# A change to a kernel

A Trainium2 kernel in raw Bass. Each change is traced through the code before it is run; then its result is given, and at the end why.

## The inputs

From the reference program:

~~~python
kernel_name = 'mk_decoder_preln_d2_seqx_r8_962f89'
~~~

The reference program's inputs, by name, type and shape:

~~~text
x: float32 [16, 64, 128]
ctx_1024: float32 [16, 64, 128]
mask_Bx1x1xS2_fk0: float32 [16, 1, 1, 64]
L0_attn_Wq: float32 [128, 128]
L0_attn_Wk: float32 [32, 128]
L0_attn_Wv: float32 [32, 128]
L0_attn_Wp: float32 [128, 128]
L0_attn_q_gain: float32 [16]
L0_xattn_Wq: float32 [128, 128]
L0_xattn_bq: float32 [128]
L0_xattn_Wk: float32 [128, 128]
L0_xattn_bk: float32 [128]
L0_xattn_Wv: float32 [128, 128]
L0_xattn_bv: float32 [128]
L0_xattn_Wo: float32 [128, 128]
L0_xattn_bo: float32 [128]
L0_ffn_gate_w: float32 [128, 8]
L0_ffn_w1: float32 [8, 128, 512]
L0_ffn_w2: float32 [8, 512, 128]
L0_ffn_w3: float32 [8, 128, 512]
L1_attn_Wqk_w: float32 [256, 128]
L1_attn_Wqk_b: float32 [256]
L1_attn_Wv_w: float32 [128, 128]
L1_attn_Wv_b: float32 [128]
L1_attn_Wn_w: float32 [16, 128]
L1_attn_Wn_b: float32 [16]
L1_attn_Wo_w: float32 [128, 128]
L1_attn_Wo_b: float32 [128]
L1_ffn_w1: float32 [128, 512]
L1_ffn_b1: float32 [512]
L1_ffn_w2: float32 [512, 128]
L1_ffn_b2: float32 [128]
~~~

## The kernel

This version passes the check below. Parts that the changes do not touch are left out, as marked.

~~~python
from contextlib import ExitStack
import numpy as np
import concourse.bass as bass
from concourse import mybir
F32 = mybir.dt.float32
BF16 = mybir.dt.bfloat16
I32 = mybir.dt.int32
ALU = mybir.AluOpType
ACT = mybir.ActivationFunctionType
X = mybir.AxisListType.X
P = 128
D = 128
BATCH, SEQ = 16, 64
NT = BATCH * SEQ // P
NQ = NT // 2
H, HD, NG, NR = 16, 8, 4, 4
E, F, FC = 8, 512, 4
# ... lines 18 to 20 left out
MAGIC = 1.5 * 2.0 ** 23
MAGIC64 = 64.0 * MAGIC
LN_EPS = 1e-5
RMS_EPS = float(np.finfo(np.float32).eps)
AUG = HD + 1
# ... lines 26 to 29 left out
DEEP = 4
# ... lines 31 to 42 left out
JOBS = [(j[0], int(j[1])) for j in (
# ... lines 44 to 60 left out
def stages():
    st = {}
    def add(name, i, engine, cost, after, bank=None, emptied_by=()):
        st[name, i] = (engine, cost, [a for a in after if a and a[1] >= 0], bank, emptied_by)
    where = {j: n for n, j in enumerate(JOBS)}
    a_jobs, d_jobs = ([n for n, (L, _) in enumerate(JOBS) if L == k] for k in "AD")
    for n, (L, t) in enumerate(JOBS):
        def before(name, n=n):
            return name, n - DEEP
        A, masked = L == "A", L != "D"
# ... lines 71 to 97 left out
        add("scores", n, "tensor", {"A": 1.34, "B": 0.8, "D": 1.05}[L],
            [("take", n), A and ("tabs", 0), L == "B" and ("krows", 0)], "Sp", [("shift", n)])
        add("shift", n, "vector", 1.33 if masked else 1.25, [("scores", n), before("values"), before("maxT")])
        if masked:
            add("maxT", n, "tensor", 0.22, [("shift", n)], "Mp", [("qadd", n)])
            add("qadd", n, "vector", 0.45, [("maxT", n)])
# ... lines 104 to 110 stand in the diff
            add("swap", n, "tensor", 0.15, [("ymax", n)], "Mp", [("yq", n)])
            add("yq", n, "vector", 0.55, [("swap", n)])
# ... lines 113 to 119 stand in the diff
        add("tk", i, "tensor", 1.6, [("textin", i // 2 * 2), ("textin", i // 2 * 2 + 1), ("params", 0)], f"FU{i % 2}", [("tkin", i)])
        add("tkin", i, "scalar", 2.84, [("tk", i)])
        add("tv", i, "tensor", 0.45, [("textin", i), ("params", 0)], "Mp", [("tvin", i)])
        add("tvin", i, "vector", 0.45, [("tv", i)])
# ... lines 124 to 133 left out
        add("text", i, "tensor", 0.25, [], "Mp", [("textin", i)])
# ... lines 135 to 142 left out
        add("pT", q, "tensor", 0.22, [("pnorm", q)], "Qp", [("pTin", q)])
# ... lines 144 to 174 left out
    for p in range(NQ):
# ... lines 176 to 184 left out
        add("got", p, "tensor", 0.45, [("pickin", p)], "Op", [("gadd", p)])
        add("gadd", p, "vector", 1.45, [("got", p)])
        add("zpow", p, "pool", 0.72, [("gadd", p)])
        add("znorm", p, "vector", 0.62, [("zpow", p), ("gT", p)])
        add("zT", p, "tensor", 0.22, [("znorm", p)], "Qp", [("zTin", p)])
# ... lines 190 to 196 stand in the diff
            add(f"hq{k}", p, "scalar", 0.6, [(f"blend{k}", p), ("zout", p - 1), k == 1 and ("hq0", p)])
        add("zout", p, "tensor", 1.85, [("hq0", p), ("hq1", p), ("params", 0)], "Mp", [("finish", p)])
# ... lines 199 to 210 left out
    for s, (_, _, after, _, _) in st.items():
# ... lines 212 to 233 left out
    for s, (_, _, _, bank, emptied_by) in st.items():
# ... lines 235 to 267 left out
def build(nc, d, out):
    ctx = ExitStack()
    with ctx:
        def sb(name, shape, dt=F32):
            return ctx.enter_context(nc.sbuf_tensor(name, shape, dt))
        def sem(name):
            return ctx.enter_context(nc.semaphore(name))
# ... lines 275 to 283 left out
        text = sb("text", [P, NT, D])
# ... lines 285 to 288 left out
        ident, emask, emask8 = const(P), const(4), const(8)
# ... lines 290 to 296 left out
        params = sb("params", [P, d["params"].shape[1]])
        param = carve(params)
        w_out, b_out = {}, {}
        w_q, w_k, w_v, b_q, b_k, b_v = {}, {}, {}, {}, {}, {}
        for L, n, c in (("B", D, 2), ("D", D + H, 1)):
# ... lines 302 to 308 left out
        ones = sb("ones", [P, P])
        ones_b = sb("ones_b", [P, P], BF16)
# ... lines 311 to 317 stand in the diff
        cgain, sgain = sb("cgain", [P, 20, HD]), sb("sgain", [P, 20, HD])
        e20, ginv = sb("e20", [P, 20]), sb("ginv", [P, 4, 1])
# ... lines 320 to 326 stand in the diff
        rstd = sb("rstd", [P, NT])
        norms, xnorm = sb("norms", [P, NT]), sb("xnorm", [P, NT])
        text_sum = sb("text_sum", [P, NT])
        minus_half, half_ = sb("minus_half", [P, 20]), sb("half", [P, 20])
        small = sb("small", [P, 4])
        xn = sb("xn", [P, DEEP, D])
        xint = sb("xint", [P, DEEP, D])
        gam = sb("gam", [P, 4, 1])
# ... lines 335 to 341 stand in the diff
        e_of = sb("e_of", [P, 4, 20])
        qn, m1, m2 = (sb(n, [P, 20, HD]) for n in ("qn", "m1", "m2"))
# ... lines 344 to 350 stand in the diff
        rden = sb("rden", [P, H])
        nexp = sb("nexp", [P, 4, H])
        y = sb("y", [P, DEEP, H, HD])
        yint = sb("yint", [P, DEEP, D])
        ygam = sb("ygam", [P, DEEP, 2])
        ymax, ybig = sb("ymax", [P, DEEP, 2]), sb("ybig", [P, 2])
        yinv = sb("yinv", [P, DEEP, 2])
        yT = sb("yT", [P, DEEP, P])
        yintT = sb("yintT", [P, DEEP, P], BF16)
        qt = sb("qt", [P, D])
        xall = sb("xall", [P, NT, D])
        xallT = sb("xallT", [P, 2, 2, P])
        xg = sb("xg", [P, WB, D])
        xgT = sb("xgT", [P, 2, P])
# ... lines 365 to 370 stand in the diff
                return [sb(f"{name}{g}", shape(SIZE[g], UNITS_OF[g]), dt) for g in range(NGRP)]
            shapes = [shape(n, u) for n, u in zip(SIZE, UNITS_OF)]
            flat = sb(name, [P, max(int(np.prod(i[1:])) for i in shapes)], dt)
# ... lines 374 to 384 left out
        mult = by_group("mult", lambda n, _: [P, 2, n], shared=False)
# ... lines 386 to 393 left out
        tab = by_group("tab", lambda _, u: [P, 2, u], I32, shared=False)
        xz = sb("xz", [P, 2, D])
        xzT = sb("xzT", [P, 2, P])
        sim, sim2 = sb("sim", [P, 2, 64]), sb("sim2", [P, 2, 64])
# ... lines 398 to 407 stand in the diff
        e4 = sb("e4", [P, 2])
        Sp = ctx.enter_context(nc.psum_tensor("Sp", [P, 1024], F32))
        FU = ctx.enter_context(nc.psum_tensor("FU", [P, 2, 512], F32))
        Qp = ctx.enter_context(nc.psum_tensor("Qp", [P, 512], F32))
        OA = ctx.enter_context(nc.psum_tensor("OA", [P, 2, 512], F32))
        Op, AC = OA[:, 0, :], OA[:, 1, :]
        Mp = ctx.enter_context(nc.psum_tensor("Mp", [P, 512], F32))
        dma_x, dma_text, dma_const, dma_param_a, dma_param = (sem(n) for n in (
            "x_loaded", "text_loaded", "consts_loaded", "params_a_loaded", "params_loaded"))
        w_loaded, xg_loaded, y_stored = ([sem(f"{n}{i}") for i in range(WB)] for n in ("w_loaded", "xg_loaded", "y_stored"))
# ... lines 418 to 424 stand in the diff
        tsum_ready, tnorm_ready, tn_ready = sem("tsum_ready"), sem("tnorm_ready"), sem("tn_ready")
        mask_ready, rows_masked = sem("mask_ready"), sem("rows_masked")
        mask_loaded, tk_mm, tk_in, tv_mm, tv_in = (sem(n) for n in ("mask_loaded", "tk_mm", "tk_in", "tv_mm", "tv_in"))
        text_mm, text_in, tn_mm, tn_in = sem("text_mm"), sem("text_in"), sem("tn_mm"), sem("tn_in")
        S = {n: sem("S_" + n) for n in (
            "var_ready rstd_ready xn_ready e_ready x_whole y_whole y_scaled xT_mm xT_in proj_mm projv_mm turn_mm took scores_mm shifted maxT_mm q_shifted again_mm "
            "exps_ready pv_mm normed quantised yT_mm yT_in out_mm x_updated ymax_ready swap_mm swap_in biased qkv_in rms_ready rms_in rotated added n_in").split()}
        C = {n: sem("C_" + n) for n in "var_ready rstd_ready xn_ready xT_mm xT_in logits_mm lg_in hot_ready rank_mm rank_took slot_ready "
             "tab_ready home_ready z_ready zexp_ready mult_ready xgT_mm xgT_in gu_mm u_in gated h_ready down_mm y_saved x_updated".split()}
        G = {n: sem("G_" + n) for n in "var_ready powers_ready xn_ready xT_mm xT_in sim_mm pick_ready pickT_mm pickT_in got_mm x_updated".split()}
        Z = {n: sem("Z_" + n) for n in "b1_ready var_ready rstd_ready xn_ready xT_mm xT_in h_mm h_in node_ready gelu_ready blended hq_ready out_mm fin".split()}
        kind = [L for L, _ in JOBS]
        tile = [t for _, t in JOBS]
        order = plan()
        def nth(n, kinds):
# ... lines 440 to 446 stand in the diff
            sp.dma_start(params_a[:, :], d["params_a"]).then_inc(dma_param_a, 16)
            sp.dma_start(text[:, :, :], d["ctx"].rearrange("(t p) n -> p t n", p=P)).then_inc(dma_text, 16)
            sp.dma_start(params[:, :], d["params"]).then_inc(dma_param, 16)
            sp.dma_start(mask8[:, :], d["mask"]).then_inc(mask_loaded, 16)
            sp.wait_ge(presets, PRESETS)
            for g in range(NGRP):
                sp.dma_start(d["xg"][g].rearrange("(p c r) n -> p c (r n)", p=P, c=2 * max(SIZE)),
                             zeros[:, :].unsqueeze(1).to_broadcast([P, 2 * max(SIZE), 512])).then_inc(cleared, 16)
# ... lines 455 to 473 left out
            def mask_rows(_):
                sp.wait_ge(mask_ready, 1)
                sp.wait_ge(tk_in, 4)
                for e in range(4):
                    for c in range(2):
                        sp.dma_start(keyT[16 * e + HD:P:64, c, e, :], mask8[e:8:4, :]).then_inc(rows_masked, 16)
# ... lines 480 to 482 left out
            for p in range(NQ):
                sp.wait_ge(Z["fin"], p + 1)
                sp.dma_start(out.rearrange("(t p) n -> p t n", p=P)[:, 2 * p:2 * p + 2, :],
                             x[:, 2 * p:2 * p + 2, :]).then_inc(stored, 16)
# ... lines 487 to 503 stand in the diff
                pool.wait_ge(C["gated"], u + 1)
                pool.wait_ge(C["u_in"], u + 1)
                nc.gpsimd.tensor_tensor(hh[:, u % NB, :], hh[:, u % NB, :], uu[:, u % NB, :], ALU.mult)\
# ... lines 507 to 516 left out
            def scatter(i):
# ... lines 518 to 521 left out
                pool.wait_ge(cleared, 16 * NGRP)
                nc.gpsimd.indirect_dma_start(d["xg"][g], bass.IndirectOffsetOnAxis(slot[g][:, k, t - FIRST[g]:t - FIRST[g] + 1], 0),
                                             xall[:, t, :], None).then_inc(scattered[g], 16)
            def gather(i):
# ... lines 526 to 528 left out
                pool.wait_ge(S["again_mm"], 2 * NT)
# ... lines 530 to 538 left out
            def text_norms(_):
                pool.wait_ge(tsum_ready, 1)
                power(norms[:, :], text_sum[:, :], half_).then_inc(tnorm_ready, 1)
# ... lines 542 to 550 left out
            def rstd_last(p):
                tt = slice(2 * p, 2 * p + 2)
                pool.wait_ge(Z["var_ready"], p + 1)
                power(rstd[:, tt], powed[:, 0, tt], minus_half).then_inc(Z["rstd_ready"], 1)
# ... lines 555 to 559 left out
        def _(pe):
            mm, tr = nc.tensor.matmul, nc.tensor.transpose
            reader = {}
            def fill(bank, *readers):
                for r in reader.get(bank, ()):
                    pe.wait_ge(*r)
                reader[bank] = readers
            pe.wait_ge(presets, PRESETS)
            pe.wait_ge(wabs_ready, 4)
            fill("Mp", (alpha_ready, 1))
            mm(Mp[:, 0:4], ones[:, :], wabs[:, :], start=True, stop=True).then_inc(alpha_mm, 1)
# ... lines 571 to 591 left out
            def turn_rows(u):
                pe.wait_ge(xg_loaded[u % WB], 16 * (u // WB + 1))
                fill("Mp", (C["xgT_in"], u + 1))
                tr(Mp[:, 0:P], xg[:, u % WB, :], ident).then_inc(C["xgT_mm"], 1)
# ... lines 596 to 608 left out
            def turn_x(n):
                fill("Mp", (S["xT_in"], n + 1))
                pe.wait_ge(S["xn_ready"], n + 1)
                if kind[n] == "A":
                    pe.wait_ge(S["x_whole"], nth(n, "A") + 1)
# ... lines 614 to 617 left out
            def project(n):
                L, b = kind[n], n % DEEP
                pe.wait_ge(S["xT_in"], n + 1)
                if L == "A":
                    pe.wait_ge(tern_ready, 1)
                    fill("Mp", (S["qkv_in"], nth(n, "A") + 1))
                    mm(Mp[:, 0:192], xintT[:, b, :], tern[:, 0:192], start=True, stop=True).then_inc(S["proj_mm"], 1)
# ... lines 625 to 627 left out
                if L == "D":
                    mm(Qp[:, 0:P], w_q[L], xnT[:, b, :], start=True, stop=True)
                    mm(Qp[:, P:2 * P], w_k[L], xnT[:, b, :], start=True, stop=True).then_inc(S["proj_mm"], 1)
                    return
                for c in range(2):
                    ins = mm(Qp[:, c * P:c * P + P], w_q[L][:, c * P:c * P + P], xnT[:, b, :], start=True, stop=True)
                ins.then_inc(S["proj_mm"], 1)
# ... lines 635 to 644 stand in the diff
                fill(f"FU{c}", (tk_in, i + 1))
                pe.wait_ge(text_in, 2 * half + 2)
                pe.wait_ge(dma_param, 16)
                mm(FU[:, c, :], w_k["B"][:, c * P:c * P + P],
# ... lines 649 to 656 left out
            def turn(n):
                b = n % DEEP
                fill("Qp", (S["took"], n + 1))
                pe.wait_ge(S["rotated"], nth(n, "A") + 1)
# ... lines 661 to 695 left out
            def scores(n):
                L = kind[n]
# ... lines 698 to 713 left out
            def scores_again(n):
                i = nth(n, "AB")
                for c in range(2):
                    fill(f"FU{c}", (S["exps_ready"], i + 1))
                if kind[n] == "A":
                    masked_out(FU, causalT_b)
                pe.wait_ge(S["q_shifted"], i + 1)
                by_key(n, FU, kind[n] != "A").then_inc(S["again_mm"], 1)
# ... lines 722 to 728 stand in the diff
                else:
                    pe.wait_ge(S["exps_ready"], nth(n, "AB") + 1)
                if L == "A":
# ... lines 732 to 746 stand in the diff
            def swap_max(n):
                i, b = nth(n, "A"), n % DEEP
                fill("Mp", (S["swap_in"], i + 1))
                pe.wait_ge(S["ymax_ready"], i + 1)
                for a in range(2):
                    ins = mm(Mp[64 * a:64 * a + 64, 0:2], ident[:, 64 - 64 * a:128 - 64 * a], ymax[:, b, :], start=True, stop=True)
                ins.then_inc(S["swap_mm"], 1)
            def turn_y(n):
                b = n % DEEP
                bank, name = out_bank(n)
# ... lines 757 to 766 stand in the diff
                bank, name = out_bank(n)
                fill(name, (S["x_updated"], n + 1))
                pe.wait_ge(S["yT_in"], n + 1)
# ... lines 770 to 815 left out
            def turn_last(p):
                pe.wait_ge(Z["xn_ready"], p + 1)
                turn_two(Qp, "Qp", xz, Z["xT_mm"], (Z["xT_in"], p + 1))
            def hidden(k):
                def piece(p):
                    bank, name = ((Qp, "Qp"), (Mp, "Mp"))[k]
                    fill(name, (Z["h_in"], 2 * p + k + 1))
                    pe.wait_ge(Z["xT_in"], p + 1)
# ... lines 824 to 827 left out
                    ins.then_inc(Z["h_mm"], 1)
                return piece
            def last_out(p):
                fill("Mp", (Z["fin"], p + 1))
                pe.wait_ge(Z["hq_ready"], 2 * p + 2)
# ... lines 833 to 836 left out
                ins.then_inc(Z["out_mm"], 1)
            pieces = dict(xT=turn_x, proj=project, turn=turn, scores=scores, maxT=turn_max,
                          again=scores_again, projv=project_values, tk=text_keys, tv=text_values, values=values, swap=swap_max, yT=turn_y, out=project_out,
                          text=turn_text, tnT=turn_tnorm, pT=turn_quarter, logits=logits, xgT=turn_rows, rank=rank,
# ... lines 841 to 845 left out
        def _(act):
# ... lines 847 to 852 left out
            def unit_out(u):
# ... lines 854 to 857 left out
                copy(uu[:, u % NB, :], FU[:, u % 2, 256:512]).then_inc(C["u_in"], 1)
            def x_whole(n):
# ... lines 860 to 863 left out
                nc.scalar.activation(xint[:, b, :], xn[:, b, :], ACT.Copy, bias=MAGIC, scale=ginv[:, i % 4, :]).then_inc(S["x_whole"], 1)
            def y_whole(n):
                i, b = nth(n, "A"), n % DEEP
                act.wait_ge(S["y_scaled"], i + 1)
                src = y[:, b, :, :].rearrange("p h c -> p (h c)")
# ... lines 869 to 872 left out
            def x_turned(n):
                b = n % DEEP
                act.wait_ge(S["xT_mm"], n + 1)
                if n >= DEEP:
                    act.wait_ge(S["proj_mm"], n - DEEP + 1)
                    act.wait_ge(S["projv_mm"], nth(n - DEEP + 1, "D"))
                if kind[n] == "A":
                    nc.scalar.activation(xintT[:, b, :], Mp[:, 0:P], ACT.Copy, bias=-MAGIC).then_inc(S["xT_in"], 1)
                else:
                    copy(xnT[:, b, :], Mp[:, 0:P]).then_inc(S["xT_in"], 1)
            def qkv_out(n):
# ... lines 884 to 887 left out
                    act.wait_ge(S["rotated"], i - 1)
                if i >= 4:
# ... lines 890 to 903 stand in the diff
                    act.wait_ge(S["turn_mm"], nth(n, "A") + 1)
                else:
                    act.wait_ge(S["proj_mm"], n + 1)
                if n >= DEEP:
                    act.wait_ge(S["scores_mm"], n - DEEP + 1)
                    act.wait_ge(S["again_mm"], nth(n - DEEP + 1, "AB"))
# ... lines 910 to 917 left out
                if L == "D":
                    for c in range(2):
                        for e in range(4):
                            ins = nc.scalar.activation(keys[:, b, c, e, :], Qp[:, P:2 * P], ACT.Identity,
                                                       bias=b_k[L][:, c, e:e + 1], scale=emask8[:, 4 * c + e:4 * c + e + 1])
                ins.then_inc(S["took"], 1)
            def text_keys_in(i):
                half, c = divmod(i, 2)
                act.wait_ge(tk_mm, i + 1)
                for e in range(4):
                    ins = nc.scalar.activation(keyT[:, c, e, 512 * half:512 * half + 512], FU[:, c, :], ACT.Identity,
                                               bias=b_k["B"][:, c, e:e + 1], scale=emask[:, e:e + 1])
                ins.then_inc(tk_in, 1)
            def mask_scaled(_):
                act.wait_ge(mask_loaded, 16)
                nc.scalar.activation(mask8[:, :], mask8[:, :], ACT.Copy, scale=OUT_OF_REACH).then_inc(mask_ready, 1)
            def exps(n):
# ... lines 935 to 938 left out
                nc.scalar.activation(pT[:, n % DEEP, :, :].rearrange("p h q -> p (h q)"), FU[:, :, :].rearrange("p c n -> p (c n)"),
                                     ACT.Exp, scale=SCALE).then_inc(S["exps_ready"], 1)
            def y_turned(n):
                b = n % DEEP
                act.wait_ge(S["yT_mm"], n + 1)
                if n >= DEEP:
# ... lines 945 to 954 stand in the diff
            def tnorm_turned(i):
# ... lines 956 to 962 left out
            def route_exps(q):
                act.wait_ge(C["z_ready"], q + 1)
                flat = zz[q][:, :, :, :].rearrange("p k t e -> p (k t e)")
                nc.scalar.activation(flat, flat, ACT.Exp).then_inc(C["zexp_ready"], 1)
# ... lines 967 to 971 left out
            def save_rows(u):
# ... lines 973 to 975 left out
                copy(ys[:, u % WB, :], AC[:, 0:P]).then_inc(C["y_saved"], 1)
            def match_turned(p):
                act.wait_ge(G["xT_mm"], p + 1)
                if p:
                    act.wait_ge(Z["h_mm"], 2 * p)
# ... lines 981 to 986 left out
            def last_turned(p):
                act.wait_ge(Z["xT_mm"], p + 1)
                act.wait_ge(G["sim_mm"], p + 1)
                copy_two(xzT[:, :, :], Qp).then_inc(Z["xT_in"], 1)
            def hidden_out(k):
                def piece(p):
                    act.wait_ge(Z["h_mm"], 2 * p + k + 1)
# ... lines 994 to 1000 stand in the diff
                    ins.then_inc(act_step, 1)
                    act.wait_ge(act_step, 2 * p + k + 1)
                    nc.scalar.activation(hi_[:, k, :], ha[:, k, :], ACT.Copy, bias=MAGIC).then_inc(Z["h_in"], 1)
                return piece
            def gelus(k):
                def piece(p):
                    act.wait_ge(Z["node_ready"], 2 * p + k + 1)
                    act.wait_ge(presets, PRESETS)
                    if p:
                        act.wait_ge(Z["hq_ready"], 2 * p + k - 1)
                    nc.scalar.activation(g0[:, k, :], hn[:, k, :], ACT.Gelu, bias=node_at[:, 0:1], scale=1.0 / 256)
                    nc.scalar.activation(g1[:, k, :], hn[:, k, :], ACT.Gelu, bias=node_at[:, 1:2], scale=1.0 / 256)\
                        .then_inc(Z["gelu_ready"], 1)
                return piece
            def whole(k):
                def piece(p):
                    act.wait_ge(Z["blended"], 2 * p + k + 1)
                    if p:
                        act.wait_ge(Z["out_mm"], p)
                    nc.scalar.activation(hq[:, 2 * k:2 * k + 2, :].rearrange("p c n -> p (c n)"), g1[:, k, :], ACT.Copy, bias=-MAGIC)\
                        .then_inc(Z["hq_ready"], 1)
                return piece
            pieces = dict(mscale=mask_scaled, xq=x_whole, yw=y_whole, xTin=x_turned, qkvout=qkv_out, take=take, exps=exps, nexp=decay, tkin=text_keys_in,
                          yTin=y_turned,
# ... lines 1025 to 1031 left out
        def _(dve):
            v = nc.vector
            count = [0]
            def link(ins):
                count[0] += 1
                ins.then_inc(step, 1)
                dve.wait_ge(step, count[0])
# ... lines 1039 to 1058 left out
            v.tensor_reduce(wabs[:, 3:4], w_p, X, ALU.add, apply_absolute_value=True).then_inc(wabs_ready, 1)
# ... lines 1060 to 1066 left out
            dve.wait_ge(presets, PRESETS)
# ... lines 1068 to 1078 left out
            def ternary(_):
                for i, (a, b) in enumerate(parts + ((192, 320),)):
                    src = w_qkv[:, a:b] if i < 3 else w_p
# ... lines 1082 to 1084 left out
                v.tensor_scalar(tern[:, :], tq[:, :], MAGIC, None, ALU.subtract).then_inc(tern_ready, 1)
# ... lines 1086 to 1091 left out
            def rope_gains(_):
                dve.wait_ge(dma_const, 16)
                v.tensor_tensor(cgain[:, :, :], rope_c, gain.unsqueeze(2).to_broadcast([P, 20, HD]), ALU.mult)
# ... lines 1095 to 1103 stand in the diff
                dve.wait_ge(S["rstd_ready"], n + 1)
                if n >= DEEP:
# ... lines 1106 to 1116 left out
            def rotate_a(n):
                i = nth(n, "A")
                b = i % 2
                dve.wait_ge(S["qkv_in"], i + 1)
# ... lines 1121 to 1128 left out
            def rotate_b(n):
# ... lines 1130 to 1143 left out
                v.tensor_tensor(qkpad[:, b, 16:24, 0:HD].rearrange("p (u g) c -> p u g c", u=2),
                                m1[:, 16:20, :].unsqueeze(1).to_broadcast([P, 2, NG, HD]),
                                m2[:, 16:20, :].unsqueeze(1).to_broadcast([P, 2, NG, HD]), ALU.add).then_inc(S["rotated"], 1)
            def add_bias(n):
                dve.wait_ge(S["projv_mm"], nth(n, "D") + 1)
                if n >= DEEP:
# ... lines 1150 to 1161 stand in the diff
                if kind[n] == "D":
                    if n >= DEEP:
                        dve.wait_ge(S["pv_mm"], n - DEEP + 1)
                    v.tensor_tensor(pT[:, n % DEEP, :, :], sc, causalT.unsqueeze(1).to_broadcast([P, H, 64]), ALU.mult)\
# ... lines 1166 to 1180 left out
            def norm(n):
                L, b = kind[n], n % DEEP
                dve.wait_ge(S["pv_mm"], n + 1)
# ... lines 1184 to 1201 stand in the diff
                dve.wait_ge(S["normed"], n + 1)
                v.tensor_reduce(ymax[:, b, :], y[:, b, :, :].rearrange("p (r h) c -> p r (h c)", r=2), X, ALU.max,
                                apply_absolute_value=True).then_inc(S["ymax_ready"], 1)
            def quantise_y(n):
                i, b = nth(n, "A"), n % DEEP
                dve.wait_ge(S["swap_mm"], i + 1)
# ... lines 1208 to 1214 stand in the diff
            def update(n):
# ... lines 1216 to 1222 stand in the diff
                    dve.wait_ge(S["biased"], nth(n, "BD") + 1)
                    v.tensor_tensor(x[:, t, :], x[:, t, :], (AC if OUT_BANK[L] == "AC" else Op)[:, 0:D], ALU.add)\
# ... lines 1225 to 1274 left out
            def spread(g):
# ... lines 1276 to 1291 left out
                v.tensor_tensor(zz[g][:, :, :, :], base[g][:, :, :, :], threshold, ALU.subtract).then_inc(C["z_ready"], 1)
# ... lines 1293 to 1327 left out
            def nodes(p, k):
                dve.wait_ge(Z["h_in"], 2 * p + k + 1)
                if p:
# ... lines 1331 to 1343 stand in the diff
                dve.wait_ge(Z["out_mm"], p + 1)
                if p:
                    dve.wait_ge(Z["fin"], p)
# ... lines 1347 to 1349 left out
                v.scalar_tensor_tensor(two(2 * p), fo[:, :], 1.0 / FIX, two(2 * p), ALU.mult, ALU.add).then_inc(Z["fin"], 1)
# ... lines 1351 to 1354 left out
            def with_params(_):
                dve.wait_ge(dma_param, 16)
                v.tensor_scalar(b1x[:, :], f_b1, FIX, None, ALU.mult).then_inc(Z["b1_ready"], 1)
# ... lines 1358 to 1364 left out
            def experts_stats(q):
                dve.wait_ge(S["x_updated"], max(job("B", 2 * q), job("B", 2 * q + 1)) + 1)
# ... lines 1367 to 1382 left out
            def match_norm(p):
# ... lines 1384 to 1389 left out
                if p:
                    dve.wait_ge(Z["xT_mm"], p)
# ... lines 1392 to 1396 left out
            def add_rows(p):
                dve.wait_ge(G["got_mm"], p + 1)
                v.tensor_tensor(two(2 * p), two(2 * p), Op[:, 0:256], ALU.add).then_inc(G["x_updated"], 1)
                dve.wait_ge(G["x_updated"], p + 1)
                moments([2 * p, 2 * p + 1]).then_inc(Z["var_ready"], 1)
            def last_norm(p):
                dve.wait_ge(Z["rstd_ready"], p + 1)
# ... lines 1404 to 1406 left out
                ins.then_inc(Z["xn_ready"], 1)
            pieces = dict(tern=ternary, tabs=tables, rope=rope_gains, tsum=text_squares, stats=job_stats, front=front, rotA=rotate_a, rotB=rotate_b, add=add_bias, shift=shift, qadd=shift_queries,
                          tvin=text_values_in,
                          norm=norm, ymax=largest_y, update=update, tnorm2=text_inverse, params=with_params,
# ... lines 1411 to 1417 left out
def layout(a):
# ... lines 1419 to 1424 left out
    def slots(m, fill=0.0):
# ... lines 1426 to 1428 left out
    def wide(v, n=P):
        return np.broadcast_to(np.asarray(v, f).reshape(1, -1), (n, np.asarray(v).size))
    eye = np.eye(P, dtype=f)
    at = np.arange(P) % 64
    emask = (np.arange(P)[:, None] // 16 % 4 == np.arange(4)).astype(f)
    emask8 = (np.arange(P)[:, None] // 8 % 8 == np.arange(8)).astype(f)
# ... lines 1435 to 1450 left out
    def column(b, ones=None):
# ... lines 1452 to 1454 left out
        return o.reshape(2, P).T
    def split(c):
        return np.stack([np.where(emask[:, e:e + 1] > 0, c, f(0)) for e in range(4)], 2)
    params = [slots(a[n + "Wq"]), slots(a[n + "Wk"]), a[n + "Wv"], a[n + "Wo"]]
# ... lines 1459 to 1465 stand in the diff
        return np.ascontiguousarray(np.concatenate([np.asarray(i).reshape(P, -1) for i in parts], 1).astype(f, copy=False))
    return {
        "mask": wide(a["mask_Bx1x1xS2_fk0"].reshape(-1), 8).astype(f),
        "consts": side_by_side(consts), "params_a": side_by_side(params_a), "params": side_by_side(params),
# ... lines 1470 to 1489 left out
~~~

## The check

Each version is built for the chip and then run in the instruction-level simulator with its race detector on. The run must end, and the outputs must be finite and agree with the reference within bounds. A version can fail by a data race, a semaphore race, a deadlock, NaN or inf, wrong values, a read of memory that it has not written, or a refusal by the build. The simulator fills memory that was never written with NaN and refuses most reads of bytes that still belong to an earlier tile.

## Change 1, to the kernel above

~~~diff
--- before.py
+++ after.py
@@ -104,7 +104,7 @@
             add("again", n, "tensor", 1.56 if A else 1.05, [("qadd", n)], "FU", [("exps", n)])
             add("exps", n, "scalar", 1.07, [("again", n), before("values")])
         add("values", n, "tensor", 1.1, [("exps" if masked else "shift", n), L == "D" and ("add", n), A and ("qkvout", n),
-                                          L == "B" and ("tvin", t // 2), before("yT")], "OA", [("norm", n)])
+                                          L == "B" and ("tvin", t // 2), before("yT")], "Op", [("norm", n)])
         add("norm", n, "vector", 0.33 if L == "D" else 0.62, [("values", n), before("yT"), L == "D" and ("nexp", n)])
         if A:
             add("ymax", n, "vector", 0.3, [("norm", n)])
@@ -113,7 +113,7 @@
             add("yw", n, "scalar", 0.5, [("yq", n)])
         ob = OUT_BANK[L]
         add("yT", n, "tensor", 0.1, [("yw" if A else "norm", n), before("out")], ob, [("yTin", n)])
-        add("yTin", n, "scalar", 0.6, [("yT", n), before("out")])
+        add("yTin", n, "scalar", 0.3, [("yT", n), before("out")])
         add("out", n, "tensor", 0.1 if A else 0.22, [("yTin", n)], ob, [("update", n)])
         add("update", n, "vector", 0.58 if A else 0.33, [("out", n), ("bias", n)])
     for i in range(4):
@@ -190,7 +190,7 @@
         add("zTin", p, "scalar", 0.42, [("zT", p), ("sim", p)])
         for k in range(2):
             add(f"zh{k}", p, "tensor", 0.8, [("zTin", p), k == 1 and ("zh0", p)], ("Qp", "Mp")[k], [(f"ha{k}", p)])
-            add(f"ha{k}", p, "scalar", 1.45, [(f"zh{k}", p), (f"nodes{k}", p - 1), *((("again", n) for n in range(len(JOBS))) if p == 0 else ()), k == 1 and ("ha0", p)])
+            add(f"ha{k}", p, "scalar", 1.45, [(f"zh{k}", p), (f"blend{k}", p - 1), *((("again", n) for n in range(len(JOBS))) if p == 0 else ()), k == 1 and ("ha0", p)])
             add(f"nodes{k}", p, "vector", 1.12, [(f"ha{k}", p), (f"gelu{k}", p - 1), (f"blend{k}", p - 1), k == 1 and ("nodes0", p)])
             add(f"gelu{k}", p, "scalar", 1.2, [(f"nodes{k}", p), (f"hq{k}", p - 1), k == 1 and ("gelu0", p)])
             add(f"blend{k}", p, "vector", 2.25, [(f"gelu{k}", p), k == 1 and ("blend0", p)])
@@ -311,7 +311,6 @@
         zeros = sb("zeros", [P, 512])
         before_b = sb("before_b", [P, P], BF16)
         tern = sb("tern", [P, 320], BF16)
-        tq = sb("tq", [P, 320])
         wabs = sb("wabs", [P, 4])
         alphas = sb("alphas", [P, 4])
         inv_alphas = sb("inv_alphas", [P, 4])
@@ -320,7 +319,7 @@
         mask8 = sb("mask8", [8, NT * P])
         shared = sb("keyT", [P, 8 * NT * P])
         keyT = shared[:, :].rearrange("p (c e n) -> p c e n", c=2, e=4)
-        textv = sb("textv", [P, NT, H, AUG])
+        textv = sb("textv", [P, NT, H, 2, AUG])
         stats = sb("stats", [P, NT, 6])
         mv = sb("mv", [P, NT, 2])
         powed = sb("powed", [P, 2, NT])
@@ -335,7 +334,7 @@
         xnT = sb("xnT", [P, DEEP, P])
         xintT = sb("xintT", [P, DEEP, P], BF16)
         qkv = sb("qkv", [P, 2, 160])
-        vn = sb("vn", [P, DEEP, D + H])
+        vn, nn = sb("vn", [P, DEEP, H, 2, HD]), sb("nn", [P, DEEP, H])
         sq = sb("sq", [P, 2, 20, HD])
         rr = sb("rr", [P, 20])
         rms = sb("rms", [P, 2, 2, 20])
@@ -344,7 +343,7 @@
         gav = sb("gav", [P, 4, 1])
         qkpad = sb("qkpad", [P, 2, 24, 16])
         mpad = sb("mpad", [P, 2, H, 16])
-        vtok = sb("vtok", [P, 4, NG, AUG])
+        vtok = sb("vtok", [P, 4, NG, 2, AUG])
         qT = sb("qT", [P, DEEP, 2, P])
         keys = sb("keys", [P, DEEP, 2, 4, P])
         pT = sb("pT", [P, DEEP, H, 64])
@@ -365,6 +364,8 @@
         th = sb("th", [P, NB, 256])
         hh = sb("hh", [P, NB, 256])
         uu = sb("uu", [P, NB, 256])
+        tq = uu[:, :, :].rearrange("p u n -> p (u n)")[:, 0:320]
+        text_sq = hh[:, :, :].rearrange("p u n -> p (u n)")
         ys = sb("ys", [P, WB, D])
         def by_group(name, shape, dt=F32, shared=True):
             if not shared:
@@ -398,10 +399,10 @@
         best = [sb(f"best{i}", [P, 2]) for i in range(2)]
         pick = sb("pick", [P, 2, P])
         pickT = sb("pickT", [P, 2, P])
-        ha, hi_, hn, hf, g0, g1 = (shared[:, 1024 * i:1024 * i + 1024].rearrange("p (k n) -> p k n", k=2) for i in range(6))
+        ha, hi_, hn, g0, g1, hq = (shared[:, 1024 * i:1024 * i + 1024].rearrange("p (k n) -> p k n", k=2) for i in range(6))
+        hq = hq.rearrange("p k (c n) -> p (k c) n", c=2)
         yr = shared[:, 6144:8192].rearrange("p (t k n) -> p t k n", t=NT, k=2)
         fo = sb("fo", [P, 2 * D])
-        hq = sb("hq", [P, FC, 256])
         b1x = sb("b1x", [P, FC])
         node_at = sb("node_at", [P, 2])
         b2x = sb("b2x", [P, D])
@@ -418,7 +419,7 @@
         scattered = [sem(f"scattered{g}") for g in range(NGRP)]
         gathered = [sem(f"gathered{t}") for t in range(NT)]
         stored = sem("stored")
-        cleared = sem("cleared")
+        cleared, blank = sem("cleared"), sem("blank")
         presets, step, act_step = sem("presets_done"), sem("dve_step"), sem("act_step")
         wabs_ready, alpha_mm, tern_ready = sem("wabs_ready"), sem("alpha_mm"), sem("tern_ready")
         alpha_ready, tabs_ready = sem("alpha_ready"), sem("tabs_ready")
@@ -440,7 +441,7 @@
             return sum(k in kinds for k in kind[:n])
         def job(L, t):
             return JOBS.index((L, t))
-        PRESETS = 13
+        PRESETS = 14
         block = ctx.enter_context(nc.Block())
         @block.sync
         def _(sp):
@@ -487,17 +488,24 @@
             sp.wait_ge(stored, 16 * NQ)
         @block.gpsimd
         def _(pool):
-            for m in (qkpad, mpad, zeros, pick):
+            for m in (qkpad, mpad, zeros, pick, vtok):
                 nc.gpsimd.memset(m[:], 0.0).then_inc(presets, 1)
-            for m in (vtok, textv, ones, ones_b):
+            for m in (ones, ones_b):
                 nc.gpsimd.memset(m[:], 1.0).then_inc(presets, 1)
             for k in range(2):
                 nc.gpsimd.memset(node_at[:, k:k + 1], 0.25 * k - MAGIC64 / 256).then_inc(presets, 1)
             nc.gpsimd.memset(minus_half[:], -0.5).then_inc(presets, 1)
             nc.gpsimd.memset(half_[:], 0.5).then_inc(presets, 1)
-            pool.wait_ge(presets, 12)
+            pool.wait_ge(presets, 11)
             nc.gpsimd.memset(qkpad[:, :, 16:24, AUG:AUG + 1], -1.0).then_inc(presets, 1)
+            for a in range(2):
+                nc.gpsimd.memset(vtok[64 * a:64 * a + 64, :, :, a, HD:AUG], 1.0).then_inc(presets, 1)
             pool.wait_ge(presets, PRESETS)
+            for m in (textv, vn):
+                nc.gpsimd.memset(m[:], 0.0).then_inc(blank, 1)
+            pool.wait_ge(blank, 2)
+            for a in range(2):
+                nc.gpsimd.memset(textv[64 * a:64 * a + 64, :, :, a, HD:AUG], 1.0).then_inc(blank, 1)
             def power(o, base, exponent):
                 return nc.gpsimd.tensor_tensor(o, base, exponent[:, 0:o.shape[1]], ALU.pow)
             def unit_h(u):
@@ -635,10 +643,11 @@
             def project_values(n):
                 fill("Mp", (S["added"], nth(n, "D") + 1))
                 pe.wait_ge(S["xT_in"], n + 1)
-                mm(Mp[:, 0:D + 8], xnT[:, n % DEEP, :], w_v["D"][:, 0:D + 8], start=True, stop=True)
+                mm(Mp[:, 0:D], xnT[:, n % DEEP, :], w_v["D"][:, 0:D], start=True, stop=True)
                 for a in range(2):
-                    ins = mm(Mp[64 * a:64 * a + 64, D + 8:D + H], xnT[:, n % DEEP, 64 - 64 * a:128 - 64 * a], w_v["D"][:, D + 8:D + H],
-                             start=True, stop=True)
+                    for r in range(2):
+                        ins = mm(Mp[64 * r:64 * r + 64, D + 8 * a:D + 8 * a + 8], xnT[:, n % DEEP, 64 * a:64 * a + 64],
+                                 w_v["D"][:, D + 8 * r:D + 8 * r + 8], start=True, stop=True)
                 ins.then_inc(S["projv_mm"], 1)
             def text_keys(i):
                 half, c = divmod(i, 2)
@@ -722,7 +731,6 @@
             def values(n):
                 L, b, t = kind[n], n % DEEP, tile[n]
                 fill("Op", (S["normed"], n + 1))
-                fill("AC", (S["normed"], n + 1))
                 if L == "D":
                     pe.wait_ge(S["shifted"], n + 1)
                     pe.wait_ge(S["added"], nth(n, "D") + 1)
@@ -732,15 +740,14 @@
                     pe.wait_ge(S["qkv_in"], nth(n, "A") + 1)
                 if L == "B":
                     pe.wait_ge(tv_in, t // 2 + 1)
+                    pe.wait_ge(blank, 4)
                 w = HD if L == "D" else AUG
                 for i in range(H // 2):
                     for r in range(2):
                         h = 8 * r + i
-                        for a in range(2):
-                            c = slice(64 * a, 64 * a + 64)
-                            o = slice(64 * (a ^ r), 64 * (a ^ r) + 64)
-                            v = {"A": vtok[c, nth(n, "A") % 4, h % NG, :], "B": textv[c, t, h, :], "D": vn[c, b, HD * h:HD * h + HD]}[L]
-                            ins = mm(OA[o, r, w * i:w * i + w], pT[c, b, h, :], v, start=True, stop=True)
+                        v = {"A": vtok[:, nth(n, "A") % 4, h % NG, :, :], "B": textv[:, t, h, :, :], "D": vn[:, b, h, :, :]}[L]
+                        ins = mm(Op[64 * r:64 * r + 64, 2 * w * i:2 * w * i + 2 * w], pT[:, b, h, :], v.rearrange("p a c -> p (a c)"),
+                                 start=True, stop=True)
                 ins.then_inc(S["pv_mm"], 1)
             def out_bank(n):
                 return (AC, "AC") if OUT_BANK[kind[n]] == "AC" else (Op, "Op")
@@ -757,10 +764,14 @@
                 fill(name, (S["yT_in"], n + 1))
                 if kind[n] == "A":
                     pe.wait_ge(S["quantised"], nth(n, "A") + 1)
-                    ins = tr(bank[:, 0:P], yint[:, b, :], ident)
+                    src = yint[:, b, :]
                 else:
                     pe.wait_ge(S["normed"], n + 1)
-                    ins = tr(bank[:, 0:P], y[:, b, :, :].rearrange("p h c -> p (h c)"), ident)
+                    src = y[:, b, :, :].rearrange("p h c -> p (h c)")
+                for a in range(2):
+                    for r in range(2):
+                        o = slice(64 * r, 64 * r + 64)
+                        ins = mm(bank[o, 64 * a:64 * a + 64], src[o, 64 * a:64 * a + 64], ident[o, o], start=True, stop=True)
                 ins.then_inc(S["yT_mm"], 1)
             def project_out(n):
                 b = n % DEEP
@@ -890,14 +901,17 @@
                     act.wait_ge(S["pv_mm"], [m for m in range(n) if kind[m] == "A"][i - 4] + 1)
                 nc.scalar.activation(sq[:, i % 2, :, :].rearrange("p s c -> p (s c)"), Mp[:, 0:160], ACT.Square)
                 copy(qkv[:, i % 2, :], Mp[:, 0:160])
-                nc.scalar.activation(vtok[:, i % 4, :, 0:HD], Mp[:, 160:192].rearrange("p (g c) -> p g c", c=HD), ACT.Copy,
-                                     scale=gav[:, i % 4, :]).then_inc(S["qkv_in"], 1)
+                for a in range(2):
+                    o = slice(64 * a, 64 * a + 64)
+                    ins = nc.scalar.activation(vtok[o, i % 4, :, a, 0:HD], Mp[o, 160:192].rearrange("p (g c) -> p g c", c=HD), ACT.Copy,
+                                               scale=gav[o, i % 4, :])
+                ins.then_inc(S["qkv_in"], 1)
             def decay(n):
                 i = nth(n, "D")
                 act.wait_ge(S["added"], i + 1)
                 if i >= 4:
                     act.wait_ge(S["normed"], [m for m in range(n) if kind[m] == "D"][i - 4] + 1)
-                nc.scalar.activation(nexp[:, i % 4, :], vn[:, n % DEEP, D:D + H], ACT.Exp, scale=-1.0).then_inc(S["n_in"], 1)
+                nc.scalar.activation(nexp[:, i % 4, :], nn[:, n % DEEP, :], ACT.Exp, scale=-1.0).then_inc(S["n_in"], 1)
             def take(n):
                 L, b = kind[n], n % DEEP
                 if L == "A":
@@ -945,10 +959,7 @@
                     act.wait_ge(S["out_mm"], n - DEEP + 1)
                 o, src = (yintT if kind[n] == "A" else yT)[:, b, :], AC if OUT_BANK[kind[n]] == "AC" else Op
                 bias = -MAGIC if kind[n] == "A" else 0.0
-                nc.scalar.activation(o[0:64, :], src[0:64, 0:P], ACT.Copy, bias=bias)
-                nc.scalar.activation(o[64:128, :].rearrange("p (a n) -> p a n", a=2),
-                                     src[64:128, 0:P].rearrange("p (a n) -> p a n", a=2)[:, ::-1, :], ACT.Copy, bias=bias)\
-                    .then_inc(S["yT_in"], 1)
+                nc.scalar.activation(o, src[:, 0:P], ACT.Copy, bias=bias).then_inc(S["yT_in"], 1)
             def text_turned(i):
                 act.wait_ge(text_mm, i + 1)
                 copy_two(textT[:, 2 * i:2 * i + 2, :], Mp).then_inc(text_in, 1)
@@ -994,7 +1005,7 @@
                     act.wait_ge(Z["b1_ready"], 1)
                     act.wait_ge(S["again_mm"], 2 * NT)
                     if p:
-                        act.wait_ge(Z["node_ready"], 2 * p + k - 1)
+                        act.wait_ge(Z["blended"], 2 * p + k - 1)
                     for i in range(2):
                         ins = nc.scalar.activation(ha[:, k, 256 * i:256 * i + 256], (Qp, Mp)[k][:, 256 * i:256 * i + 256],
                                                    ACT.Identity, bias=b1x[:, 2 * k + i:2 * k + i + 1], scale=FIX)
@@ -1095,9 +1106,9 @@
                 link(v.tensor_tensor(sgain[:, :, :], rope_s, gain.unsqueeze(2).to_broadcast([P, 20, HD]), ALU.mult))
             def text_squares(_):
                 dve.wait_ge(dma_text, 16)
-                link(v.tensor_tensor(hq[:, :, :].rearrange("p c n -> p (c n)"), text[:, :, :].rearrange("p t n -> p (t n)"),
+                link(v.tensor_tensor(text_sq, text[:, :, :].rearrange("p t n -> p (t n)"),
                                      text[:, :, :].rearrange("p t n -> p (t n)"), ALU.mult))
-                v.tensor_reduce(text_sum[:, :], hq[:, :, :].rearrange("p c (a n) -> p (c a) n", n=D), X, ALU.add)\
+                v.tensor_reduce(text_sum[:, :], text_sq.rearrange("p (t n) -> p t n", n=D), X, ALU.add)\
                     .then_inc(tsum_ready, 1)
             def front(n):
                 L, t, b = kind[n], tile[n], n % DEEP
@@ -1150,12 +1161,21 @@
                     dve.wait_ge(S["pv_mm"], n - DEEP + 1)
                     if kind[n - DEEP] == "D":
                         dve.wait_ge(S["n_in"], nth(n - DEEP + 1, "D"))
-                v.tensor_tensor(vn[:, n % DEEP, :], Mp[:, 0:D + H], b_v["D"], ALU.add).then_inc(S["added"], 1)
+                dve.wait_ge(blank, 4)
+                for a in range(2):
+                    o = slice(64 * a, 64 * a + 64)
+                    v.tensor_tensor(vn[o, n % DEEP, :, a, :], Mp[o, 0:D].rearrange("p (h c) -> p h c", c=HD),
+                                    b_v["D"][o, 0:D].rearrange("p (h c) -> p h c", c=HD), ALU.add)
+                v.tensor_tensor(nn[:, n % DEEP, :], Mp[:, D:D + H], b_v["D"][:, D:D + H], ALU.add).then_inc(S["added"], 1)
             def text_values_in(i):
                 dve.wait_ge(tv_mm, i + 1)
-                v.tensor_tensor(textv[:, 2 * i:2 * i + 2, :, 0:HD], Mp[:, 0:256].rearrange("p (t h c) -> p t h c", t=2, c=HD),
-                                b_v["B"].rearrange("p (h c) -> p h c", c=HD).unsqueeze(1).to_broadcast([P, 2, H, HD]), ALU.add)\
-                    .then_inc(tv_in, 1)
+                dve.wait_ge(blank, 4)
+                for a in range(2):
+                    o = slice(64 * a, 64 * a + 64)
+                    ins = v.tensor_tensor(textv[o, 2 * i:2 * i + 2, :, a, 0:HD], Mp[o, 0:256].rearrange("p (t h c) -> p t h c", t=2, c=HD),
+                                          b_v["B"][o, :].rearrange("p (h c) -> p h c", c=HD).unsqueeze(1).to_broadcast([64, 2, H, HD]),
+                                          ALU.add)
+                ins.then_inc(tv_in, 1)
             def shift(n):
                 dve.wait_ge(S["scores_mm"], n + 1)
                 sc = Sp[:, :].rearrange("p (h k) -> p h k", h=H)
@@ -1184,18 +1204,18 @@
                 if n >= DEEP:
                     dve.wait_ge(S["yT_mm"], n - DEEP + 1)
                 w = HD if L == "D" else AUG
-                o = OA[:, :, 0:8 * w].rearrange("p r (h c) -> p r h c", c=w)
-                out = y[:, b, :, :].rearrange("p (r h) c -> p r h c", r=2)
+                o = Op[:, 0:H * w].rearrange("p (h a c) -> p a h c", a=2, c=w)
+                out = y[:, b, :, :].rearrange("p (a h) c -> p a h c", a=2)
                 if L == "D":
                     j = nth(n, "D")
                     dve.wait_ge(S["n_in"], j + 1)
-                    v.tensor_tensor(out, o, nexp[:, j % 4, :].rearrange("p (r h) -> p r h", r=2).unsqueeze(3).to_broadcast([P, 2, 8, HD]),
+                    v.tensor_tensor(out, o, nexp[:, j % 4, :].rearrange("p (a h) -> p a h", a=2).unsqueeze(3).to_broadcast([P, 2, 8, HD]),
                                     ALU.mult).then_inc(S["normed"], 1)
                     return
                 if n:
                     dve.wait_ge(S["normed"], n)
-                link(v.reciprocal(rden[:, :].rearrange("p (r h) -> p r h", r=2), o[:, :, :, HD]))
-                v.tensor_tensor(out, o[:, :, :, 0:HD], rden[:, :].rearrange("p (r h) -> p r h", r=2).unsqueeze(3).to_broadcast([P, 2, 8, HD]),
+                link(v.reciprocal(rden[:, :].rearrange("p (a h) -> p a h", a=2), o[:, :, :, HD]))
+                v.tensor_tensor(out, o[:, :, :, 0:HD], rden[:, :].rearrange("p (a h) -> p a h", a=2).unsqueeze(3).to_broadcast([P, 2, 8, HD]),
                                 ALU.mult).then_inc(S["normed"], 1)
             def largest_y(n):
                 i, b = nth(n, "A"), n % DEEP
@@ -1208,7 +1228,7 @@
                 dve.wait_ge(S["ymax_ready"], i + 1)
                 if i:
                     dve.wait_ge(S["y_scaled"], i)
-                v.tensor_tensor(ybig[:, :], ymax[:, b, :], Mp[:, 0:2][:, ::-1], ALU.max).then_inc(S["swap_in"], 1)
+                v.tensor_tensor(ybig[:, :], ymax[:, b, :], Mp[:, 0:2], ALU.max).then_inc(S["swap_in"], 1)
                 dve.wait_ge(S["swap_in"], i + 1)
                 link(v.tensor_scalar(ygam[:, b, :], ybig[:, :], 1e-8, 1.0 / 127.0, ALU.max, ALU.mult))
                 v.reciprocal(yinv[:, b, :], ygam[:, b, :]).then_inc(S["y_scaled"], 1)
@@ -1216,7 +1236,10 @@
                 L, t, b = kind[n], tile[n], n % DEEP
                 dve.wait_ge(S["out_mm"], n + 1)
                 if L == "A":
-                    link(v.tensor_tensor(small[:, 3:4], ygam[:, b, 0:1], alphas[:, 3:4], ALU.mult))
+                    for a in range(2):
+                        o = slice(64 * a, 64 * a + 64)
+                        ins = v.tensor_tensor(small[o, 3:4], ygam[o, b, a:a + 1], alphas[o, 3:4], ALU.mult)
+                    link(ins)
                     v.scalar_tensor_tensor(x[:, t, :], AC[:, 0:D], small[:, 3:4], x[:, t, :], ALU.mult, ALU.add)\
                         .then_inc(S["x_updated"], 1)
                 else:
@@ -1331,13 +1354,13 @@
                     dve.wait_ge(Z["gelu_ready"], 2 * p - 1 + k)
                 hi, n_ = hi_[:, k, :], hn[:, k, :]
                 link(v.tensor_scalar(n_, hi, MAGIC + 32.0, MAGIC64, ALU.subtract, ALU.add))
-                v.scalar_tensor_tensor(hf[:, k, :], n_, MAGIC64, hi, ALU.subtract, ALU.subtract).then_inc(Z["node_ready"], 1)
+                v.scalar_tensor_tensor(hi, n_, MAGIC64, hi, ALU.subtract, ALU.subtract).then_inc(Z["node_ready"], 1)
             def blend(p, k):
                 a, b = g0[:, k, :], g1[:, k, :]
                 dve.wait_ge(Z["gelu_ready"], 2 * p + k + 1)
                 dve.wait_ge(Z["node_ready"], 2 * p + k + 1)
                 link(v.tensor_tensor(b, a, b, ALU.subtract))
-                link(v.scalar_tensor_tensor(b, hf[:, k, :], MAGIC, b, ALU.add, ALU.mult))
+                link(v.scalar_tensor_tensor(b, hi_[:, k, :], MAGIC, b, ALU.add, ALU.mult))
                 link(v.scalar_tensor_tensor(b, b, 1.0 / 64, a, ALU.mult, ALU.add))
                 v.tensor_scalar(b, b, FIX, MAGIC, ALU.mult, ALU.add).then_inc(Z["blended"], 1)
             def finish(p):
@@ -1459,7 +1482,7 @@
     params += [column(a[n + "bq"], (HD, 1.0)), split(column(a[n + "bk"], (AUG, -1.0))), wide(a[n + "bv"]), wide(a[n + "bo"])]
     wqk, bqk = a["L1_attn_Wqk_w"], a["L1_attn_Wqk_b"]
     params += [wqk[:D].T, wqk[D:].T, a["L1_attn_Wv_w"].T, a["L1_attn_Wn_w"].T, a["L1_attn_Wo_w"].T]
-    params += [bqk[:D, None], np.where(emask8 > 0, bqk[D:, None], f(0)), wide(a["L1_attn_Wv_b"]), wide(a["L1_attn_Wn_b"]), wide(a["L1_attn_Wo_b"])]
+    params += [bqk[:D, None], np.where(emask8 > 0, bqk[D:, None], f(0)), wide(a["L1_attn_Wv_b"]), np.repeat(np.tile(a["L1_attn_Wn_b"].reshape(2, 8), (1, 2)), 64, 0), wide(a["L1_attn_Wo_b"])]
     params += [a["L0_ffn_gate_w"], a["L1_ffn_w1"],
                a["L1_ffn_b1"].reshape(FC, P).T, a["L1_ffn_w2"].reshape(FC, P, D).transpose(1, 0, 2), wide(a["L1_ffn_b2"])]
     def side_by_side(parts):
~~~

### Trace

1. Hunks in order.
- Planner: `values` bank "OA" becomes "Op"; `yTin` cost; `ha{k}` follows `blend{k}`.
- `tq` dropped as a tensor; `textv`, `vtok` gain an axis of 2; `vn` becomes [P,4,16,2,8], `nn` new.
- `tq` aliases `uu`, `text_sq` aliases `hh`.
- `hf` removed; `hq` moves into `shared[:, 5120:6144]`.
- Semaphore `blank`; `PRESETS` 13 to 14; Pool memsets rewritten.
- `project_values`: four matmuls into `Mp[:, 128:144]`.
- `values`: no `fill("AC")`, K=128 matmuls into `Op`, waits `blank`.
- `turn_y`: four 64×64 matmuls replace `tr`.
- `qkv_out`, `decay`, `y_turned`, `hidden_out` (wait on `blended`).
- `text_squares`, `add_bias`, `text_values_in`, `norm`, `quantise_y`, `update`, `nodes`, `blend`; host bias `Wn_b`.

2. Does `presets` add up? Memsets: 5 + 2 + 2 + 1 + 1 = 11, matching `pool.wait_ge(presets, 11)`. Then one `qkpad` and two `vtok` memsets give 14 = `PRESETS`. The old count was 4+4+2+2 = 12, plus 1 = 13, consistent. The wait at 11 comes before any twelfth increment, so the zeroing of `vtok` and `qkpad` is complete before the ones column is written.

3. `blank`: two zero memsets, `pool.wait_ge(blank, 2)`, two memsets of ones, total 4. `add_bias`, `text_values_in` and B-`values` each wait for 4. D-`values` reads the zero halves of `vn` after `S["added"]`, whose producer waited for `blank` 4. A-`values` reads `vtok` after `pe.wait_ge(presets, PRESETS)`. ScalarE writes `vtok` after the projection matmul, which follows that PE wait. All first reads are covered.

4. Space, bytes per partition. `textv` 4608 to 9216 (+4608); `vn` 2304 to 4096, `nn` 256 (+2048); `vtok` 576 to 1152 (+576); `tq` −1280; `hq` −4096. Net +1856. The total cannot be formed from the printed lines. `text_sq` must hold NT·D = 1024 elements; `hh` is NB·256, which needs NB = 4; the value of NB is left out. `tq` needs 320, so NB ≥ 2.

5. Values in `values`. `pT[:, b, h, :]` is [128, 64]: partition (a, key), column query. `v` is [128, 2w], nonzero in half a only on partitions 64a..64a+63. Output `Op[64r:64r+64, 2wi:2wi+2w]` holds query on partition (r, q), columns (a, c). Last trip i=7, w=9: columns 126..143, inside the bank. `norm` reads `Op[:, 0:144]` as (h a c) with h of size 8, and writes `y` as (a, i, c). So `y[(r,q), (a,i,c)]` is batch a, head 8r+i. The D scale `nexp[(r,q), (a,i)]`: `project_values` writes `Mp[(r,q), 128+8a+i]` from tokens 64a.. and weight columns 128+8r+i, matching. Bias `tile(reshape(2,8),(1,2))` repeated 64 gives row (r,q), column (a,i) = b[8r+i]. Consistent. All these matmuls contract over 128 partitions, one row tile.

6. Quantisation. `ymax[:, b, a]` is now per column half a; the token (a,q) has its other heads on partition (1−r, q), same column a. `swap_max` exchanges partition halves, so dropping `[:, ::-1]` is right. In `update`, token partition (a,q) takes `ygam[o, b, a]`, inputs start on the same partition, and `link(ins)` on the last of two precedes the read of `small`. The lines of `y_whole` that apply `yinv` are left out.

7. `turn_y` values. `mm(bank[o, 64a:64a+64], src[o, 64a:64a+64], ident[o, o])` computes `out[m, n] = src[(r,n), 64a+m]`, written at partition 64r+m, column 64a+n. That gives feature (r,i,c) on partitions with query n. The column index is then 64a+n = token (a,q). The layout is feature by token, so the plain copy in `y_turned` is correct. Each matmul has `start=True` and disjoint columns, nothing accumulates. For A jobs `yint` holds values near MAGIC multiplied through an fp32 identity matmul; the Trainium skill does not say whether that is bit-exact, so this remains a smaller risk.

8. `turn_y` and row tiles. Trips for n=0:
- a=0, r=0: operands start at partition 0 (row tile 0, K=64), output partitions 0..63, columns 0..63.
- a=0, r=1: operands at partition 64 (row tile 64), output partitions 64..127, columns 0..63.
- a=1, r=0: row tile 0, partitions 0..63, columns 64..127.
- a=1, r=1: row tile 64, partitions 64..127, columns 64..127.
Two row tiles write one bank with no wait between them. Is it a collision? The Trainium skill, PSUM — Partial Sum Buffer, quotes the rule that different row tiles may not access one bank at once, and states the measured error for different row tiles into one bank × quadrant. Here row tile 0 writes only quadrants 0–1 and row tile 64 only quadrants 2–3. The old `values` did more: for r=0 and r=1, row tile 0 wrote `OA[o, r]` with `o = a ^ r`, and within bank r the tiles a=0 and a=1 took opposite partition halves, also disjoint quadrants. The check here rests on the slice `o` being used for both operands and output, which keeps each quadrant to a single row tile. Neighbours: the previous and next writers of the bank are gated by `fill(name, (S["yT_in"], n + 1))` and `fill(name, (S["x_updated"], n + 1))`.

9. Removed `fill("AC", ...)`. `values` and `norm` no longer touch `AC`, so neither the wait nor the reader entry is needed. `norm` reads only `Op`, guarded by `fill("Op", (S["normed"], n + 1))`. The planner line that interpreted "OA" is left out; "Op" is a name already used by `got`.

10. `hi_` in place. `nodes` overwrites `hi_[:, k]` after `h_in`; `blend` reads it after `node_ready`. Next ScalarE write, p=1, k=0: waits `blended` ≥ 1, the increment of `blend0` at p=0; k=1: ≥ 2, `blend1`; p=3, k=1: ≥ 6. The read sits behind `link`s before that increment. Deadlock? The planner now places `ha{k}` after `blend{k}` of p−1, so the wait can be met.

11. `hq` in `shared`. Slots: `ha` 0, `hi_` 1, `hn` 2, `g0` 3, `g1` 4, `hq` 5, `yr` from 6144. `whole` writes `hq` after `blended` ← `gelu_ready` ← `node_ready` ← `h_in`, and `hidden_out` waits `again_mm` ≥ 2·NT, the last `keyT` reads. Reuse is gated by `act.wait_ge(Z["out_mm"], p)`. Shape [P, 4, 256] as before.

12. Aliases `tq`/`uu`, `text_sq`/`hh`. `uu` is first written in `unit_out`, in the expert phase, which depends through `x_updated` on A jobs, which wait `tern_ready`, raised by the last reader of `tq`. `hh` is first written by VectorE or ScalarE in lines left out. `text_sq` is last read by the reduce raising `tsum_ready`; later `link` waits on `step` on VectorE come after it, and the expert phase follows many of them. Whether the detector counts an engine's later increment as covering an earlier unsignalled instruction matters also for the two unsignalled `vn` writes; the Trainium skill, PSUM — Partial Sum Buffer, states strict FIFO queues for VectorE, and `S["added"]` rides on the last of three.

13. Weighing. No printed line gives a certain fault. Possible ones, in order of meeting: SBUF growth of 1856 bytes against an unknown total, NB ≠ 4, a row-tile report in `turn_y`, exactness of MAGIC values through the identity matmul, and the alias ordering. The riskiest new access is the four-matmul write in `turn_y`, closed by `o = slice(64 * r, 64 * r + 64)` serving both row tile and output partitions. A pass is the likelier outcome.

Verdict before the run: it passes the check (chance of passing: 66 in 100).

### Result

The version failed with a data race.

~~~text
RaceCondition: Serialization hazard (Pool instruction with Q7 core 4 writing SBUF partitions 64-79 then Pool instruction with Q7 core 0 writing SBUF partitions 64-79): the earlier instruction is Pool instruction #16 and engine Pool is only synchronized with Pool instructions through #15 when the current instruction issues; two Q7 cores both reading, or both writing, the same 16 SBUF partitions at the same time can corrupt data and hang the Pool engine (seen on trn2 hardware). Make the Pool engine wait for the earlier instruction's completion before it issues the current one.
Earlier instruction:
I-1134 :  PL Memset wait:S[presets_done]>=11 out=[dt.float32@qkpad_set+265:[[768, 128], [384, 2], [16, 8]]] mode=Const constant=3212836864  update:S[presets_done]++1
Current instruction:
I-1136 :  PL Memset out=[dt.float32@vtok_set+18449:[[288, 64], [18, 16]]] mode=Const constant=1065353216  update:S[presets_done]++1
~~~

## Trying a fix

The earlier instruction, Pool #16 (I-1134), sets `qkpad` to -1.0 on 128 partitions, so Q7 core 4 writes partitions 64-79. The current one, I-1136, is the a=1 memset of `vtok`: offset 18449 = 64 * 288 + 17 starts at partition 64, and cores count from there, so core 0 writes 64-79. The only wait, `pool.wait_ge(presets, 11)`, precedes #16. The new half-partition memset sets the fault off. A repair must complete #16 before the a=1 memset; a wait at 12 directly behind `qkpad` does that, with both `vtok` memsets still after it. The same slip follows `textv`: its a=1 memset has core 0 on 64-79, with no wait before a later full-partition Pool write such as `power`. That needs `blank` at 4.

~~~diff
--- before.py
+++ after.py
@@ -499,4 +499,5 @@
             pool.wait_ge(presets, 11)
             nc.gpsimd.memset(qkpad[:, :, 16:24, AUG:AUG + 1], -1.0).then_inc(presets, 1)
+            pool.wait_ge(presets, 12)
             for a in range(2):
                 nc.gpsimd.memset(vtok[64 * a:64 * a + 64, :, :, a, HD:AUG], 1.0).then_inc(presets, 1)
@@ -507,4 +508,5 @@
             for a in range(2):
                 nc.gpsimd.memset(textv[64 * a:64 * a + 64, :, :, a, HD:AUG], 1.0).then_inc(blank, 1)
+            pool.wait_ge(blank, 4)
             def power(o, base, exponent):
                 return nc.gpsimd.tensor_tensor(o, base, exponent[:, 0:o.shape[1]], ALU.pow)
~~~

Eleven memsets plus `qkpad` make exactly 12, so the first wait can be met and `PRESETS` stays 14. The `blank` wait counts two zero and two ones memsets, all issued before it, so neither wait can deadlock. The a=0 and a=1 halves use the same cores on different partitions and need nothing between them. What remains is a fault hidden behind this one: the `hh` and `uu` aliases, the row tiles in `turn_y`, or changed values. A pass is likelier. Chance of passing: 82 in 100.

The patched version passed the check.

The run confirms that the wait at 12 removes the reported hazard and that both waits can be met; the patched version was not run on a chip. It cures the fault and keeps the whole change, giving up the overlap of `qkpad` with the `a = 0` memset of `vtok`. No run tested the wait on `blank` alone: "with no wait before a later full-partition Pool write" guesses at left-out lines, so that need is only likely.

## Why change 1 failed

The deciding rule is the message's own: two Q7 cores may not both write the same 16 partitions at once, whichever tensors they write. The Trainium skill, GPSIMD Engine Reference, agrees that consecutive Pool instructions are no barrier between cores. Whether the two meet on a chip depends on timing, and this version was not run on one.

In the first kernel the `qkpad` memset followed a wait for all earlier ones, and `pool.wait_ge(presets, PRESETS)` came directly after it.

The trace in hindsight. Step 2 visited the lines but tested only the count and same-byte order: "The wait at 11 comes before any twelfth increment, so the zeroing of `vtok` and `qkpad` is complete before the ones column is written." That is true, but the three memsets after that wait were never compared with each other. The step took it that Pool writes to different tensors need no order. Step 3 likewise checked only the other engines' uses of `textv`, `vn` and `vtok`, not the Pool instruction after the last `textv` memset. Step 13's "No printed line gives a certain fault" is therefore false. Step 7's "disjoint columns" is also false as worded: the two `r` trips of one `a` write the same columns on different partitions, as step 8 lists, though its conclusion that nothing accumulates stands. The counts 14, 4 and +1856 hold. The risks it ranked (space, `turn_y` row tiles, exactness, aliases) all stand in the patched version, which settles them for the build and the simulator only.

To carry over. When a change adds a GpSimd instruction whose operand starts at a partition other than 0, check it against the Pool instructions before and after it whose operands start at another partition. Where two different cores would both read, or both write, the same 16 partitions, even in different tensors, the Pool engine must wait for the earlier instruction's completion before it issues the later one.
